# Stacked graph-attention layers with layer norms over sixteen 512-node graphs

A Trainium2 kernel in raw Bass, and a series of changes to it. Each change is traced through the code, then its result is given.

Five engines walk the same merged stage list `order`: first `program(0, None)`, then a loop of `program(t + 1, t)`, then the last back half, so the front half of one graph overlaps the back half of the graph before it. `pe` writes transposes and most products into one ring of `RING` = 3 PSUM banks per half; each job raises a `full` count on `pe` and a `drained` count on the engine that evacuates it, and `Count.wait` awaits `b * self.per_graph + n` of such a count. According to the Trainium skill, "TensorE: Matmul & The Clock Gate", matmuls start and complete in program order, so a raised `full` count vouches for all earlier `pe` work. Attention logits live in `Z`, which has two head slots per half: `dve` writes them, `act` exponentiates them in place and `pe` transposes them. `xtf` holds the front half's transposed input, then under the name `rz1` the reciprocal row sums of heads 1 to 8, and then those heads' normalised outputs.

## The inputs

The reference program's inputs, by name, type and shape:

~~~text
x: float32 [16, 512, 256]
adj: int32 [512, 512]
L0_gnn_W: float32 [256, 128]
L0_gnn_a: float32 [2, 128, 1]
L1_gnn_Wq: float32 [256, 256]
L1_gnn_bq: float32 [256]
L1_gnn_Wk: float32 [256, 256]
L1_gnn_bk: float32 [256]
L1_gnn_Wv: float32 [256, 256]
L1_gnn_bv: float32 [256]
L1_gnn_Wo: float32 [256, 256]
L1_gnn_bo: float32 [256]
L2_gnn_W: float32 [256, 256]
L2_gnn_a_src: float32 [256]
L2_gnn_a_dst: float32 [256]
L3_gnn_W_heads: float32 [4, 256, 256]
L3_gnn_a_heads: float32 [4, 512]
L3_gnn_W_out: float32 [1024, 256]
L3_gnn_a_out: float32 [512]
L3_gnn_w1: float32 [256, 256]
L3_gnn_b1: float32 [256]
L3_gnn_w2: float32 [256, 256]
L3_gnn_b2: float32 [256]
L3_gnn_ln_gamma: float32 [256]
L3_gnn_ln_beta: float32 [256]
~~~

## The kernel

This version passes the check below. Parts that the changes do not touch are left out, as marked.

~~~python
from contextlib import ExitStack
import concourse.bass as bass
from concourse import mybir
F32 = mybir.dt.float32
F32R = mybir.dt.float32r
BF16 = mybir.dt.bfloat16
I32 = mybir.dt.int32
ALU = mybir.AluOpType
ACT = mybir.ActivationFunctionType
P = 128
B, N, D = 16, 512, 256
T = N // P
K = D // P
O0 = D // 2
H1 = 8
DH = D // H1
H3 = 4
BANK = 512
RING = 3
FAR = float(2 ** 60)
EPS = 1e-5
SCALE = float(DH) ** -0.5
SLOPE = {"L0": 0.2, "L2": 0.2, "L3": 0.01}
F_HEADS, B_HEADS = H1 + 2, H3 + 1
# ... lines 25 to 47 left out
def banks(half, stage, h):
    if stage in ("scores", "ptrans"):
        return T
    if stage in ("fcols", "fbc"):
        return 1
    if stage == "wh":
        return 1 if (half, h) == ("f", 0) else 2
    if stage == "attn":
        return (1 if h == 0 else 2 if h == 9 else 0) if half == "f" else 2
    if stage == "zbc":
        return 2 if half == "f" else 1
    return {"xpose": 2, "qk": 4, "v": 2, "oproj": 2, "w1": 2, "w2": 2}.get(stage, 0)
WEIGHT = {"xpose": 2, "fcols": 1, "bias": 1, "fbc": 4, "wh": 3, "exp": 3, "ptrans": 2, "attn": 3,
          "norm": 4, "qk": 6, "v": 3, "scores": 2.5, "zbc": 1.5, "oproj": 3, "w1": 3, "w2": 3, "affine": 2,
          "addh": 0, "xbo": 0, "xbeta": 0, "store": 0}
def merged(front, back):
    placed = []
    for half, stages in (("f", front), ("b", back)):
        total = sum(WEIGHT[s] for s, _ in stages)
        at = 0.0
        for n, (s, h) in enumerate(stages):
            placed.append((at / total, half, n, s, h))
            at += WEIGHT[s]
    return [(half, s, h) for _, half, _, s, h in sorted(placed)]
def first_jobs(half, stages):
    at, first = 0, {}
    for s, h in stages:
        if banks(half, s, h):
            first[s, h] = at
            at += banks(half, s, h)
    return first, at
class Count:
    def __init__(self, sem, per_graph):
        self.sem, self.per_graph = sem, per_graph
        self.met = {}
    def wait(self, eng, b, n, rider=None):
        if isinstance(b, int):
            if b * self.per_graph + n:
                eng.wait_ge(self.sem, b * self.per_graph + n)
            return
        if self.met.get((id(eng), id(b)), (-1, b))[0] >= n:
            return
        self.met[id(eng), id(b)] = n, b
        value = b * self.per_graph + n
        if rider is not None:
            eng.lower_val(value)
            eng.wait_ge(*rider)
        eng.wait_ge(self.sem, value)
class Ring:
    def __init__(self, ctx, nc, half, stages):
        self.first, self.jobs = first_jobs(half, stages)
        self.bank = [ctx.enter_context(nc.psum_tensor(f"{half}_ring{k}", [P, BANK], F32)) for k in range(RING)]
        uses = [(self.jobs - k + RING - 1) // RING for k in range(RING)]
        self.full = [Count(ctx.enter_context(nc.semaphore(f"{half}_full{k}")), uses[k]) for k in range(RING)]
        self.drained = [Count(ctx.enter_context(nc.semaphore(f"{half}_drained{k}")), uses[k]) for k in range(RING)]
    def job(self, stage, h, n=0):
        return self.first[stage, h] + n
    def ps(self, job):
        return self.bank[job % RING]
    def claim(self, pe, b, job):
        self.drained[job % RING].wait(pe, b, job // RING)
    def filled(self, ins, job):
        ins.then_inc(self.full[job % RING].sem, 1)
    def await_full(self, eng, b, job, rider=None):
        self.full[job % RING].wait(eng, b, job // RING + 1, rider)
    def taken(self, ins, job):
        ins.then_inc(self.drained[job % RING].sem, 1)
    def await_taken(self, eng, b, job, rider=None):
        self.drained[job % RING].wait(eng, b, job // RING + 1, rider)
def graph_layers(nc, x, adj, w, out):
    ctx = ExitStack()
    with ctx:
        def sb(name, shape, dt=F32):
            return ctx.enter_context(nc.sbuf_tensor(name, shape, dt))
        def sem(name):
            return ctx.enter_context(nc.semaphore(name))
# ... lines 124 to 126 left out
        heads_out = [ctx.enter_context(nc.psum_tensor(f"heads_out{k}", [P, BANK], F32)) for k in range(K)]
        W0 = sb("W0", [P, K, O0])
        WQ, WK, WV, WO = (sb(n, [P, K, D]) for n in ("WQ", "WK", "WV", "WO"))
# ... lines 130 to 133 left out
        WA = sb("WA", [P, 40])
# ... lines 135 to 155 left out
        Z = {h: sb(f"Z{h}", [P, 2, T, N]) for h in "fb"}
        FC = {h: sb(f"FC{h}", [P, T, 8]) for h in "fb"}
        G = {h: sb(f"G{h}", [P, 2, T]) for h in "fb"}
        NG = {h: sb(f"NG{h}", [P, 2, T]) for h in "fb"}
        NM = {h: sb(f"NM{h}", [P, 2, T]) for h in "fb"}
        ZS = {h: sb(f"ZS{h}", [P, 2, T]) for h in "fb"}
        RZ = {h: sb(f"RZ{h}", [P, 2, T]) for h in "fb"}
        zs1 = sb("zs1", [P, T, H1])
        rz1 = xtf[:, :, :].rearrange("p k (a d) -> p (k a) d", a=K)
        ST = {h: sb(f"ST{h}", [P, T, 6]) for h in "fb"}
        MV = {h: sb(f"MV{h}", [P, T, 2]) for h in "fb"}
        VE = {h: sb(f"VE{h}", [P, T]) for h in "fb"}
        RS = {h: sb(f"RS{h}", [P, T]) for h in "fb"}
# ... lines 169 to 191 left out
        def logit_steps(half, h):
            if half == "b":
                return 3 * h
            return 0 if h == 0 else 3 + (h - 1)
        def zbuf(half, h):
            return Z[half][:, h % 2]
        def pt(half, h):
            return ptf[:, h % 2] if half == "f" else ptb[:, :, :]
        def last_user(half, h):
            return (0, h - 2) if h >= 2 else (-1, F_HEADS - 2 + h)
        def await_zbuf(eng, half, b, h):
            back, before = last_user(half, h)
            if back and half == "b":
                normed["b"].wait(eng, b, 0)
                return
            if back and isinstance(b, int) and b == 0:
                return
            r = ring[half]
            r.await_full(eng, b + back, r.job("ptrans", before, T - 1))
        def additive(half, h):
            return half == "b" or h in (0, 9)
        def slope(half, h):
            return SLOPE["L3"] if half == "b" else SLOPE["L0"]
        def wa_of(half, h):
            if half == "f":
                return WA[:, 0:4].rearrange("p (k c) -> p k c", k=K) if h == 0 else \
                    WA[:, 4:8].rearrange("p (k c) -> p k c", k=K)
            return WA[:, 8:24].rearrange("p (k c) -> p k c", k=K) if h == 0 else \
                WA[:, 24:40].rearrange("p (k c) -> p k c", k=H3 * K)
        def fcol(half, h, which):
            c = 2 * h if half == "b" and h < H3 else 0
            return FC[half][:, :, c + which:c + which + 1]
        order = merged(front_stages(), back_stages())
        rider = (s_adj, 16)
        block = ctx.enter_context(nc.Block())
        def stages_of(b_front, b_back):
            for half, stage, h in order:
                b = b_front if half == "f" else b_back
                if b is not None:
                    yield half, stage, h, b
        @block.sync
        def _(sp):
            zf = Z["f"][:, :, :, :].rearrange("p a t n -> p (a t n)")
            zb = Z["b"][:, :, :, :].rearrange("p a t n -> p (a t n)")
            sp.dma_start(x_in[:, :, :], x[0]).then_inc(x_loaded.sem, 16)
            sp.dma_start(zb[:, 0:T * N].bitcast(I32), adj).then_inc(s_adj, 16)
            loads = [(A0, "a0"), (A2, "a2"), (A3, "a3"), (A4, "a4"), (zf[:, 0:256], "w0t"), (zf[:, 256:768], "w2t"),
                     (zf[:, T * N:2 * T * N], "w3t"), (zb[:, T * N:2 * T * N], "w4t"),
# ... lines 240 to 243 left out
            for dst, name in loads:
                dst = dst[(slice(None),) * len(dst.shape)]
                sp.dma_start(dst, w[name]).then_inc(s_w, 16)
            def one(a, b):
                return a[bass.ds(b, 1)].rearrange("o p t d -> (o p) t d")
            def program(b_front, b_back):
                for half, stage, h, b in stages_of(b_front, b_back):
                    if (half, stage) == ("f", "v"):
                        fr.await_taken(sp, b, fr.job("qk", 1, 3), rider)
                        for r in range(4):
                            rows = slice(DH * r, DH * (r + 1))
                            done = stacked[r].sem
                            for q in range(2):
                                sp.dma_start(stack[0:DH, :, q, r, :].bitcast(F32),
                                             parts[rows, :, 1 + q]).then_inc(done, 16)
                            for g, first in ((1, 1), (2, 0)):
                                src = parts[rows].rearrange("p m (a c) n -> p c (m a) n", c=2)
                                sp.dma_start(stack[DH * g:DH * (g + 1), :, :, r, :]
                                             .rearrange("p m q n -> p (m q) n").bitcast(F32),
                                             src[:, first]).then_inc(done, 16)
                    if (half, stage, h) == ("f", "norm", 0) and not (isinstance(b, int) and b == B - 1):
                        normed["f"].wait(sp, b, T, rider)
                        src = x[b + 1] if isinstance(b, int) else one(x, b + 1)
                        sp.dma_start(x_in[:, :, :], src).then_inc(x_loaded.sem, 16)
                    if (half, stage) == ("b", "store"):
                        normed["b"].wait(sp, b, 2 * T, rider)
                        dst = out[b] if isinstance(b, int) else one(out, b)
                        sp.dma_start(dst, ob[:, :, :]).then_inc(stored.sem, 16)
            program(0, None)
            with sp.Fori(0, B - 2) as t:
                program(t + 1, t)
            program(B - 1, B - 2)
            program(None, B - 1)
            stored.wait(sp, B - 1, 16)
        @block.tensor
        def _(pe):
            pe.wait_ge(s_w, 16 * N_LOADS)
            pe.wait_ge(s_id, 3)
            zf = Z["f"][:, :, :, :].rearrange("p a t n -> p (a t n)")
            zb = Z["b"][:, :, :, :].rearrange("p a t n -> p (a t n)")
            w0t, w2t = zf[:, 0:256], zf[:, 256:768].rearrange("p (o f) -> p o f", o=K)
            w3t = zf[:, T * N:2 * T * N].rearrange("p (h o f) -> p h o f", h=H3, o=K)
            w4t = zb[:, T * N:2 * T * N].rearrange("p (o f) -> p o f", o=K)
            wa = heads_out[0]
            for k in range(K):
                fs = slice(k * P, (k + 1) * P)
                pe.matmul(wa[:, 2 * k:2 * k + 2], w0t[:, fs], A0[:, :], start=True, stop=True)
# ... lines 291 to 302 left out
            def turn(r, job, col, src):
                return pe.transpose(r.ps(job)[:, col:col + P], src, ident[:, :])
# ... lines 305 to 324 left out
            def input_ready(half, h, b):
                r = ring[half]
                if (half, h) == ("b", 4):
                    elu_done.wait(pe, b, H3)
                    return ht, H3 * K
                layer = {0: 0, 9: 2}.get(h, 1) if half == "f" else 0
                for k in range(K):
                    r.await_taken(pe, b, r.job("xpose", layer, k))
                return (xtf if half == "f" else xtb), K
# ... lines 334 to 345 left out
            def fbc(half, h, b):
                r = ring[half]
                r.await_taken(pe, b, r.job("fcols", 0 if half == "b" and h < H3 else h))
                job = r.job("fbc", h)
                r.claim(pe, b, job)
                for t in range(T):
                    last = turn(r, job, t * P, fcol(half, h, 1)[:, t, :].broadcast_to([P, P]))
                r.filled(last, job)
# ... lines 354 to 365 left out
                        else:
                            wt = W3[:, k, h, :] if h < H3 else W4[:, k, :]
                        last = pe.matmul(r.ps(job)[:, t % per * n:(t % per + 1) * n], src[:, k, t * P:(t + 1) * P], wt,
                                         start=k == 0, stop=k == tiles - 1)
                    if t % per == per - 1:
                        r.filled(last, job)
            def ptrans(half, h, b):
                r = ring[half]
                for t in range(T):
                    job = r.job("ptrans", h, t)
                    probs[half].wait(pe, b, T * h + t + 1)
                    r.claim(pe, b, job)
                    for j in range(T):
                        last = turn(r, job, j * P, zbuf(half, h)[:, t, j * P:(j + 1) * P])
                    r.filled(last, job)
            def turned_ready(half, h, b):
                r = ring[half]
                for t in range(T - RING, T):
                    r.await_taken(pe, b, r.job("ptrans", h, t))
            def attn(half, h, b):
                r = ring[half]
                turned_ready(half, h, b)
                if (half, h) == ("f", 0) or (half, h) == ("f", 9) or (half, h) == ("b", 4):
                    for n in range(banks(half, "wh", h)):
                        r.await_taken(pe, b, r.job("wh", h, n))
                    n = O0 if (half, h) == ("f", 0) else D
                    per = BANK // n
                    whs = whf if half == "f" else whb[:, 0]
                    for t in range(T):
                        job = r.job("attn", h, t // per)
                        if t % per == 0:
                            r.claim(pe, b, job)
                        for j in range(T):
                            last = pe.matmul(r.ps(job)[:, t % per * n:(t % per + 1) * n],
                                             pt(half, h)[:, j, t * P:(t + 1) * P], whs[:, j, 0:n],
                                             start=j == 0, stop=j == T - 1)
                        if t % per == per - 1:
                            r.filled(last, job)
                elif half == "f":
                    m, g = (h - 1) // 4, (h - 1) % 4
                    if h == 1:
                        for n in range(2):
                            r.await_taken(pe, b, r.job("v", 1, n))
                        o_ready.wait(pe, b, 0)
                    for j in range(T):
                        last = pe.matmul(heads_out[m][DH * g:DH * (g + 1), :], whf[:, j, DH * (h - 1):DH * h],
                                         pt(half, h)[:, j, :], start=j == 0, stop=j == T - 1)
                    last.then_inc(heads_done.sem, 1)
                else:
                    for n in range(2):
                        r.await_taken(pe, b, r.job("wh", h, n))
                    for k in range(K):
                        job = r.job("attn", h, k)
                        r.claim(pe, b, job)
                        for j in range(T):
                            last = pe.matmul(r.ps(job)[:, :], whb[:, h % 2, j, k * P:(k + 1) * P],
                                             pt(half, h)[:, j, :], start=j == 0, stop=j == T - 1)
                        r.filled(last, job)
# ... lines 424 to 440 left out
            def scores(h, b):
                m, g = (h - 1) // 4, (h - 1) % 4
                stacked[g].wait(pe, b, 64)
                for t in range(T):
                    job = fr.job("scores", h, t)
                    fr.claim(pe, b, job)
                    fr.filled(pe.matmul(fr.ps(job)[:, :], stack[0:3 * DH, m, 0, g, t * P:(t + 1) * P],
                                        stack[0:3 * DH, m, 1, g, :], start=True, stop=True), job)
            def project(r, stage, h, b, first, weights, src, ready):
                ready()
                for m in range(K):
                    job = r.job(stage, h, first + m)
                    r.claim(pe, b, job)
                    for k in range(K):
                        last = pe.matmul(r.ps(job)[:, :], weights[:, k, m * P:(m + 1) * P], src[:, k, :],
                                         start=k == 0, stop=k == K - 1)
                    r.filled(last, job)
            def project_nodes(r, stage, h, b, weights, src, ready):
                ready()
                for t in range(T):
                    job = r.job(stage, h, t // 2)
                    if t % 2 == 0:
                        r.claim(pe, b, job)
                    for k in range(K):
                        last = pe.matmul(r.ps(job)[:, t % 2 * D:(t % 2 + 1) * D], src[:, k, t * P:(t + 1) * P],
                                         weights[:, k, :], start=k == 0, stop=k == K - 1)
                    if t % 2 == 1:
                        r.filled(last, job)
            def program(b_front, b_back):
                for half, stage, h, b in stages_of(b_front, b_back):
                    if stage == "xpose":
                        xpose(half, h, b)
                    elif stage == "fcols":
                        fcols(half, h, b)
                    elif stage == "fbc":
                        fbc(half, h, b)
                    elif stage == "wh":
                        wh(half, h, b)
                    elif stage == "ptrans":
                        ptrans(half, h, b)
                    elif stage == "attn":
                        attn(half, h, b)
                    elif stage == "zbc":
                        zbc(half, h, b)
                    elif stage == "scores":
                        scores(h, b)
                    elif stage == "qk":
                        for i, weights in enumerate((WQ, WK)):
                            project(fr, "qk", 1, b, K * i, weights, xtf, lambda: input_ready("f", 1, b))
                    elif stage == "v":
                        project_nodes(fr, "v", 1, b, WV, xtf, lambda: None)
                    elif stage == "oproj":
                        project_nodes(fr, "oproj", 1, b, WO, xtf, lambda: o_ready.wait(pe, b, K))
                    elif stage == "w1":
                        project(bk, "w1", 4, b, 0, FF1, xtb,
                                lambda: [bk.await_taken(pe, b, bk.job("xpose", 4, k)) for k in range(K)])
                    elif stage == "w2":
                        project_nodes(bk, "w2", 4, b, FF2, ex[:, :].rearrange("p (k n) -> p k n", k=K),
                                      lambda: [bk.await_taken(pe, b, bk.job("w1", 4, k)) for k in range(K)])
            program(0, None)
            with pe.Fori(0, B - 1) as t:
                program(t + 1, t)
            program(None, B - 1)
        def evac(eng, copy, me, half, stage, h, b):
            r = ring[half]
            def take(job, dst, src=None):
                r.await_full(eng, b, job)
                r.taken(copy(dst, r.ps(job)[:, :] if src is None else src), job)
            if stage == "xpose":
                xt = xtf if half == "f" else xtb
                for k in range(K):
                    if me == ("act", "dve")[k]:
                        take(r.job("xpose", h, k), xt[:, k, :])
            elif stage == "fcols" and me == "act":
                n = wa_of(half, h).shape[2]
                take(r.job("fcols", h), FC[half][:, :, 0:n],
                     r.ps(r.job("fcols", h))[:, 0:T * n].rearrange("p (t c) -> p t c", t=T))
            elif stage == "wh":
                whs = whf if half == "f" else whb[:, h % 2]
                if (half, h) == ("f", 0):
                    if me == "act":
                        job = r.job("wh", 0)
                        take(job, whs[:, :, 0:O0], r.ps(job)[:, :].rearrange("p (t n) -> p t n", t=T))
                else:
                    for n in range(2):
                        if me == ("act", "dve")[n]:
                            job = r.job("wh", h, n)
                            take(job, whs[:, 2 * n:2 * n + 2, :], r.ps(job)[:, :].rearrange("p (t n) -> p t n", t=2))
            elif stage == "ptrans":
                for t in range(T):
                    mine = "dve" if (half == "f" and 1 <= h <= H1 and t % 2) or (additive(half, h) and t == 3) else "act"
                    if me == mine:
                        if (half, h) == ("f", 1):
                            for g in range(4):
                                stacked[g].wait(eng, b, 64)
                        job = r.job("ptrans", h, t)
                        take(job, pt(half, h)[:, :, t * P:(t + 1) * P],
                             r.ps(job)[:, :].rearrange("p (j i) -> p j i", j=T))
        @block.scalar
        def _(act):
            act.wait_ge(s_wa, 1)
            act.activation(WA[:, :], heads_out[0][:, 0:40], ACT.Copy).then_inc(s_wa, 1)
            act.wait_ge(s_w, 16 * N_LOADS)
            def copy(dst, src):
                return act.activation(dst, src, ACT.Copy)
            def exp(half, h, b):
                logits[half].wait(act, b, logit_steps(half, h) + (3 if additive(half, h) else 1))
                z = zbuf(half, h)
                for t in range(T):
                    total = ZS[half][:, h % 2, t:t + 1] if additive(half, h) else zs1[:, t, h - 1:h]
                    act.activation(z[:, t, :], z[:, t, :], ACT.Exp, bias=NM[half][:, h % 2, t:t + 1],
                                   scale=1.0 if additive(half, h) else SCALE,
                                   accum_out=total).then_inc(probs[half].sem, 1)
            def program(b_front, b_back):
                for half, stage, h, b in stages_of(b_front, b_back):
                    r = ring[half]
                    evac(act, copy, "act", half, stage, h, b)
                    if stage == "exp":
                        exp(half, h, b)
                    elif stage == "qk":
                        for n in range(2 * K):
                            i, m = divmod(n, K)
                            job = r.job("qk", 1, n)
                            r.await_full(act, b, job)
                            act.activation(parts[:, m, 1 + i, :].bitcast(F32R), r.ps(job)[:, :], ACT.Identity,
                                           bias=BQK[:, i, m:m + 1]).then_inc(high_part.sem, 1)
                    elif (half, stage) == ("f", "zbc"):
                        for m in range(K):
                            job = r.job("zbc", 1, m)
                            r.await_full(act, b, job)
                            r.taken(copy(rzbf[:, m, :], r.ps(job)[:, :]), job)
                    elif (half, stage) == ("b", "zbc"):
                        job = r.job("zbc", h)
                        r.await_full(act, b, job)
                        r.taken(copy(rzbb[:, :], r.ps(job)[:, :]), job)
                    elif (half, stage) == ("b", "attn"):
                        for k in range(K):
                            r.await_taken(act, b, r.job("attn", h, k))
                        act.activation(ex[:, :], pre[:, :], ACT.Exp).then_inc(ex_done.sem, 1)
                    elif stage == "w1":
                        for m in range(K):
                            job = r.job("w1", 4, m)
                            r.await_full(act, b, job)
                            r.taken(act.activation(ex[:, m * N:(m + 1) * N], r.ps(job)[:, :], ACT.Relu,
                                                   bias=B1[:, m:m + 1]), job)
            program(0, None)
            with act.Fori(0, B - 1) as t:
                program(t + 1, t)
            program(None, B - 1)
        @block.gpsimd
        def _(pool):
            pool.memset(ident[:, :], 0.0).then_inc(s_id, 1)
            pool.wait_ge(s_id, 1)
            pool.affine_select(out=ident[:, :], in_=ident[:, :], compare_op=ALU.not_equal, fill=1.0,
                               base=0, pattern=[[-1, P]], channel_multiplier=1).then_inc(s_id, 1)
            pool.memset(minus_half[:, :], -0.5).then_inc(s_id, 1)
            pool.wait_ge(s_id, 3)
            pool.wait_ge(s_wa, 1)
            pool.wait_ge(s_mask, 1)
            pool.wait_ge(s_w, 16 * N_LOADS)
            def row(v):
                return v[:, :].unsqueeze(1).broadcast_to([P, T, D])
            def program(b_front, b_back):
                for half, stage, h, b in stages_of(b_front, b_back):
                    r = ring[half]
                    if stage == "bias":
                        r.await_taken(pool, b, r.job("fcols", 0 if half == "b" and h < H3 else h))
                        await_zbuf(pool, half, b, h)
                        for t in range(T):
                            pool.tensor_tensor(zbuf(half, h)[:, t, :], mask[:, t, :],
                                               fcol(half, h, 0)[:, t, :].broadcast_to([P, N]),
                                               ALU.add).then_inc(biased[half].sem, 1)
                    elif stage == "addh":
                        r.await_taken(pool, b, r.job("wh", 0))
                        x_loaded.wait(pool, b, 16)
                        normed["f"].wait(pool, b, 0)
                        pool.tensor_tensor(yf[:, :, O0:D], x_in[:, :, O0:D], whf[:, :, 0:O0],
                                           ALU.add).then_inc(added["f"].sem, 1)
                    elif stage == "xbo":
                        normed["f"].wait(pool, b, T)
                        pool.tensor_tensor(yf[:, :, :], xf[:, :, :], row(BO), ALU.add).then_inc(added["f"].sem, 1)
                    elif stage == "xbeta":
                        normed["f"].wait(pool, b, 3 * T)
                        normed["b"].wait(pool, b, 0)
                        pool.tensor_tensor(xb[:, :, :], xf[:, :, :], row(BETA), ALU.add).then_inc(added["b"].sem, 1)
                    elif stage == "w2":
                        elu_done.wait(pool, b, B_HEADS)
                        pool.tensor_tensor(yb[:, :, :], ob[:, :, :], row(B2), ALU.add).then_inc(added["b"].sem, 1)
                    elif stage == "affine":
                        normed["b"].wait(pool, b, T)
                        pool.tensor_tensor(yb[:, :, :], ob[:, :, :], row(GAMMA), ALU.mult) \
                            .then_inc(added["b"].sem, 1)
                    elif stage == "norm":
                        n = h if half == "f" else h - 3
                        stats[half].wait(pool, b, 3 * n + 3)
                        pool.tensor_tensor(RS[half][:, :], VE[half][:, :], minus_half[:, :],
                                           ALU.pow).then_inc(rstd[half].sem, 1)
            program(0, None)
            with pool.Fori(0, B - 1) as t:
                program(t + 1, t)
            program(None, B - 1)
        @block.vector
        def _(dve):
            dve.wait_ge(s_adj, 16)
            zb = Z["b"][:, :, :, :].rearrange("p a t n -> p (a t n)")
            dve.tensor_scalar(mask[:, :, :].rearrange("p t n -> p (t n)"), zb[:, 0:T * N].bitcast(I32), FAR, -FAR,
                              ALU.mult, ALU.add).then_inc(s_mask, 1)
            dve.wait_ge(s_mask, 1)
            dve.wait_ge(s_w, 16 * N_LOADS)
            dve.wait_ge(s_wa, 2)
            def copy(dst, src):
                return dve.tensor_copy(dst, src)
            def maxima(half, h, b):
                r = ring[half]
                z, g, ng, nm = zbuf(half, h), G[half][:, h % 2], NG[half][:, h % 2], NM[half][:, h % 2]
                step = logit_steps(half, h)
                if additive(half, h):
                    job = r.job("fbc", h)
                    r.await_full(dve, b, job, rider)
                    for t in range(T):
                        index = (0 if h == 0 else 1) if half == "f" else h
                        biased[half].wait(dve, b, T * index + t + 1, rider)
                        last = dve.tensor_tensor_reduce(z[:, t, :], r.ps(job)[:, :], z[:, t, :], 1.0, -3e38,
                                                        ALU.add, ALU.max, g[:, t:t + 1])
                    r.taken(last, job)
                    r.await_taken(dve, b, job)
                    dve.tensor_scalar(ng, g, -1.0, None, ALU.mult).then_inc(logits[half].sem, 1)
                    flat = z.rearrange("p t n -> p (t n)")
                    dve.scalar_tensor_tensor(out=flat, in0=flat, scalar=slope(half, h), in1=flat,
                                             op0=ALU.mult, op1=ALU.max).then_inc(logits[half].sem, 1)
                    logits[half].wait(dve, b, step + 1)
                    dve.scalar_tensor_tensor(out=nm, in0=ng, scalar=slope(half, h), in1=ng,
                                             op0=ALU.mult, op1=ALU.min).then_inc(logits[half].sem, 1)
                else:
                    for t in range(T):
                        job = r.job("scores", h, t)
                        r.await_full(dve, b, job, rider)
                        r.taken(dve.tensor_tensor_reduce(z[:, t, :], r.ps(job)[:, :], mask[:, t, :], 1.0, -3e38,
                                                         ALU.add, ALU.max, g[:, t:t + 1]), job)
                    r.await_taken(dve, b, job)
                    dve.tensor_scalar(nm, g, -SCALE, None, ALU.mult).then_inc(logits[half].sem, 1)
            def recip(half, h, b):
                probs[half].wait(dve, b, T * h + T)
                if (half, h) == ("f", H1):
                    dve.reciprocal(rz1[:, :, :].rearrange("p t (h d) -> p (t h) d", h=H1),
                                   zs1[:, :, :].rearrange("p t h -> p (t h)").unsqueeze(2)
                                   .broadcast_to([P, T * H1, DH])).then_inc(recips["f"].sem, 1)
                else:
                    dve.reciprocal(RZ[half][:, h % 2, :], ZS[half][:, h % 2, :]).then_inc(recips[half].sem, 1)
            def elu(h, b, dst):
                ex_done.wait(dve, b, h + 1)
                dve.tensor_scalar(ex[:, :], ex[:, :], 1.0, -1.0, ALU.min, ALU.add).then_inc(elu_low.sem, 1)
                elu_low.wait(dve, b, h + 1)
                dve.tensor_tensor(dst, pre[:, :], ex[:, :], ALU.max).then_inc(elu_done.sem, 1)
            def attn(half, h, b):
                r = ring[half]
                if half == "f" and not additive(half, h):
                    return
                rz = RZ[half][:, h % 2]
                if half == "f":
                    recips["f"].wait(dve, b, 1 if h == 0 else 3)
                    n = O0 if h == 0 else D
                    per = BANK // n
                    src = x_in if h == 0 else xf
                    for t in range(T):
                        job = r.job("attn", h, t // per)
                        if t % per == 0:
                            r.await_full(dve, b, job)
                        last = dve.scalar_tensor_tensor(out=yf[:, t, 0:n], in0=r.ps(job)[:, t % per * n:(t % per + 1) * n],
                                                        scalar=rz[:, t:t + 1], in1=src[:, t, 0:n],
                                                        op0=ALU.mult, op1=ALU.add)
                        if t % per == per - 1:
                            r.taken(last, job)
                elif h < H3:
                    r.await_taken(dve, b, r.job("zbc", h))
                    for k in range(K):
                        job = r.job("attn", h, k)
                        r.await_full(dve, b, job)
                        r.taken(dve.tensor_tensor(pre[:, k * N:(k + 1) * N], r.ps(job)[:, :], rzbb[:, :], ALU.mult), job)
                    elu(h, b, ht[:, K * h:K * (h + 1), :].rearrange("p k n -> p (k n)"))
                else:
                    recips["b"].wait(dve, b, B_HEADS)
                    for t in range(T):
                        job = r.job("attn", h, t // 2)
                        if t % 2 == 0:
                            r.await_full(dve, b, job)
                        last = dve.tensor_scalar(pre[:, t * D:(t + 1) * D], r.ps(job)[:, t % 2 * D:(t % 2 + 1) * D],
                                                 rz[:, t:t + 1], None, ALU.mult)
                        if t % 2 == 1:
                            r.taken(last, job)
                    stored.wait(dve, b, 0)
                    elu(h, b, ob[:, :, :].rearrange("p t d -> p (t d)"))
            def norm(half, n, y, dst, b, ready):
# ... lines 734 to 736 left out
                last.then_inc(stats[half].sem, 1)
                stats[half].wait(dve, b, 3 * n + 1, rider)
                for t in range(T):
                    last = dve.bn_aggr(MV[half][:, t, :], ST[half][:, t, :])
                last.then_inc(stats[half].sem, 1)
                stats[half].wait(dve, b, 3 * n + 2)
                dve.tensor_scalar(VE[half][:, :], MV[half][:, :, 1], EPS, None, ALU.add).then_inc(stats[half].sem, 1)
                rstd[half].wait(dve, b, n + 1)
                for t in range(T):
                    dve.tensor_scalar(dst[:, t, :], y[:, t, :], MV[half][:, t, 0:1], RS[half][:, t:t + 1],
                                      ALU.subtract, ALU.mult).then_inc(normed[half].sem, 1)
            def program(b_front, b_back):
                for half, stage, h, b in stages_of(b_front, b_back):
# ... lines 750 to 760 left out
                            job = r.job("qk", 1, n)
                            high_part.wait(dve, b, n + 1)
                            r.taken(dve.scalar_tensor_tensor(
                                out=parts[:, m, 3 * i, :].bitcast(F32R), in0=r.ps(job)[:, :],
                                scalar=BQK[:, i, m:m + 1], in1=parts[:, m, 1 + i, :],
                                op0=ALU.add, op1=ALU.subtract), job)
                    elif stage == "v":
                        for n in range(2):
                            job = r.job("v", 1, n)
                            r.await_full(dve, b, job)
                            r.taken(dve.tensor_tensor(whf[:, 2 * n:2 * n + 2, :],
                                                      r.ps(job)[:, :].rearrange("p (t n) -> p t n", t=2),
                                                      BV[:, :].unsqueeze(1).broadcast_to([P, 2, D]), ALU.add), job)
                    elif (half, stage) == ("f", "zbc"):
                        heads_done.wait(dve, b, H1)
                        for m in range(K):
                            r.await_taken(dve, b, r.job("zbc", 1, m))
                        for m in range(K):
                            dve.tensor_tensor(xtf[:, m, :], heads_out[m][:, :], rzbf[:, m, :],
                                              ALU.mult).then_inc(o_ready.sem, 1)
                    elif stage == "oproj" or stage == "w2":
                        y = yf if stage == "oproj" else yb
                        added[half].wait(dve, b, 2)
                        for n in range(2):
                            job = r.job(stage, h, n)
                            r.await_full(dve, b, job)
                            r.taken(dve.tensor_tensor(y[:, 2 * n:2 * n + 2, :],
                                                      r.ps(job)[:, :].rearrange("p (t n) -> p t n", t=2),
                                                      y[:, 2 * n:2 * n + 2, :], ALU.add), job)
                    elif (half, stage) == ("f", "norm"):
                        def ready():
                            for job in {0: [r.job("attn", 0)], 1: [r.job("oproj", 1, k) for k in range(2)],
                                        2: [r.job("attn", 9, k) for k in range(2)]}[h]:
                                r.await_taken(dve, b, job)
                            if h == 0:
                                added["f"].wait(dve, b, 1)
                                if not isinstance(b, int):
                                    added["b"].wait(dve, b - 1, 1)
                                    bk.await_full(dve, b - 1, bk.job("xpose", 0, K - 1))
                        norm("f", h, yf, xf, b, ready)
                    elif (half, stage, h) == ("b", "norm", 3):
                        norm("b", 0, yb, ob, b,
                             lambda: [r.await_taken(dve, b, r.job("w2", 4, k)) for k in range(2)])
                    elif (half, stage, h) == ("b", "norm", 4):
                        norm("b", 1, yb, ob, b, lambda: summed.wait(dve, b, 1))
                    elif stage == "affine":
                        added["b"].wait(dve, b, 3)
                        dve.tensor_tensor(yb[:, :, :], yb[:, :, :], xb[:, :, :], ALU.add).then_inc(summed.sem, 1)
            program(0, None)
            with dve.Fori(0, B - 1) as t:
                program(t + 1, t)
            program(None, B - 1)
N_LOADS = 25
def kernel(**inputs):
    import numpy as np
    import concourse.bacc as bacc
    from concourse.bass_utils import run_bass_kernel_spmd as run
    a = {k: np.asarray(v) for k, v in inputs.items()}
    def tiles(m):
        return m.reshape(m.shape[0] // P, P, *m.shape[1:]).swapaxes(0, 1)
    def rows(v):
        return np.broadcast_to(v, (P, v.shape[0]))
    h0, w3, a3 = a["L0_gnn_a"], a["L3_gnn_W_heads"], a["L3_gnn_a_heads"]
    data = {
        "x": a["x"].reshape(B, T, P, D).swapaxes(1, 2), "adj": tiles(a["adj"]).reshape(P, T * N),
        "w0": tiles(a["L0_gnn_W"]), "w0t": a["L0_gnn_W"].T, "a0": h0[:, :, 0].T,
        "wq": tiles(a["L1_gnn_Wq"].T), "wk": tiles(a["L1_gnn_Wk"].T), "wv": tiles(a["L1_gnn_Wv"].T),
# ... lines 828 to 842 left out
    dram = {k: nc.dram_tensor(k + "_dram", v.shape, mybir.dt.from_np(v.dtype), kind="ExternalInput").ap()
            for k, v in data.items()}
    out = nc.dram_tensor("out_dram", (B, P, T, D), F32, kind="ExternalOutput").ap()
# ... lines 846 to 850 left out
~~~

## The check

Each version is built for the chip and then run in the instruction-level simulator with its race detector on. The run must end, and the outputs must be finite and agree with the reference within bounds. A version can fail by a data race (a PSUM bank conflict among them), a semaphore race, a deadlock, NaN or inf, wrong values, a read of memory that it has not written, or a refusal by the build. The simulator fills memory that was never written with NaN and refuses most reads of bytes that still belong to an earlier tile.

## Change 1, to the kernel above

~~~diff
--- before.py
+++ after.py
@@ -79,15 +79,11 @@
 class Count:
     def __init__(self, sem, per_graph):
         self.sem, self.per_graph = sem, per_graph
-        self.met = {}
     def wait(self, eng, b, n, rider=None):
         if isinstance(b, int):
             if b * self.per_graph + n:
                 eng.wait_ge(self.sem, b * self.per_graph + n)
             return
-        if self.met.get((id(eng), id(b)), (-1, b))[0] >= n:
-            return
-        self.met[id(eng), id(b)] = n, b
         value = b * self.per_graph + n
         if rider is not None:
             eng.lower_val(value)
@@ -380,7 +376,7 @@
                     r.filled(last, job)
             def turned_ready(half, h, b):
                 r = ring[half]
-                for t in range(T - RING, T):
+                for t in range(T):
                     r.await_taken(pe, b, r.job("ptrans", h, t))
             def attn(half, h, b):
                 r = ring[half]
@@ -672,9 +668,12 @@
                     dve.scalar_tensor_tensor(out=nm, in0=ng, scalar=slope(half, h), in1=ng,
                                              op0=ALU.mult, op1=ALU.min).then_inc(logits[half].sem, 1)
                 else:
+                    await_zbuf(dve, half, b, h)
                     for t in range(T):
                         job = r.job("scores", h, t)
-                        r.await_full(dve, b, job, rider)
+                        r.await_full(dve, b, job, rider if t else None)
+                        if t == 0:
+                            dve.wait_ge(*rider)
                         r.taken(dve.tensor_tensor_reduce(z[:, t, :], r.ps(job)[:, :], mask[:, t, :], 1.0, -3e38,
                                                          ALU.add, ALU.max, g[:, t:t + 1]), job)
                     r.await_taken(dve, b, job)
~~~

The change drops the `met` record, so every register-valued wait is issued, widens `turned_ready` to all `T` jobs, and has `maxima` call `await_zbuf` and place `rider` differently for the scores heads. Two things are to be checked: whether each wait now issued names a count its semaphore reaches, and whether the `ptrans` job awaited by `await_zbuf` can fill without later work from `dve`.

`met` was keyed by `(id(eng), id(b))` and returned only when the stored `n` was at least the new one. Each extra wait therefore repeats, on the same engine and graph, a count no higher than one awaited earlier in that trip, and `then_inc` only adds. In `turned_ready`, `ptrans` jobs 0 and 3 share a bank, so job 0 needs one drain fewer than job 3, which was awaited already. `rider` is `(s_adj, 16)`, awaited by the first line of `dve`. Every count is reached.

`last_user` names head `h - 2`, or head 9 of the graph before for `h` = 1. `Z` has two slots, and `pe` can claim the fourth `scores` bank only after `dve` drains the first, with the instruction that overwrites `z[:, 0, :]`. So that `ptrans` must precede `scores` of `h` on `pe`, or the passing kernel above would transpose overwritten logits. Matmuls complete in program order, so the `scores` job awaited next cannot be full before the `ptrans` job is. The added wait asks nothing more of `dve`.

Verdict: it passes the check.

Result: the version passed the check.

## Change 2, to the kernel above

~~~diff
--- before.py
+++ after.py
@@ -270,7 +270,8 @@
                         dst = out[b] if isinstance(b, int) else one(out, b)
                         sp.dma_start(dst, ob[:, :, :]).then_inc(stored.sem, 16)
             program(0, None)
-            with sp.Fori(0, B - 2) as t:
+            program(1, 0)
+            with sp.Fori(1, B - 2) as t:
                 program(t + 1, t)
             program(B - 1, B - 2)
             program(None, B - 1)
@@ -498,7 +499,8 @@
                         project_nodes(bk, "w2", 4, b, FF2, ex[:, :].rearrange("p (k n) -> p k n", k=K),
                                       lambda: [bk.await_taken(pe, b, bk.job("w1", 4, k)) for k in range(K)])
             program(0, None)
-            with pe.Fori(0, B - 1) as t:
+            program(1, 0)
+            with pe.Fori(1, B - 1) as t:
                 program(t + 1, t)
             program(None, B - 1)
         def evac(eng, copy, me, half, stage, h, b):
@@ -584,7 +586,8 @@
                             r.taken(act.activation(ex[:, m * N:(m + 1) * N], r.ps(job)[:, :], ACT.Relu,
                                                    bias=B1[:, m:m + 1]), job)
             program(0, None)
-            with act.Fori(0, B - 1) as t:
+            program(1, 0)
+            with act.Fori(1, B - 1) as t:
                 program(t + 1, t)
             program(None, B - 1)
         @block.gpsimd
@@ -636,7 +639,8 @@
                         pool.tensor_tensor(RS[half][:, :], VE[half][:, :], minus_half[:, :],
                                            ALU.pow).then_inc(rstd[half].sem, 1)
             program(0, None)
-            with pool.Fori(0, B - 1) as t:
+            program(1, 0)
+            with pool.Fori(1, B - 1) as t:
                 program(t + 1, t)
             program(None, B - 1)
         @block.vector
@@ -672,6 +676,7 @@
                     dve.scalar_tensor_tensor(out=nm, in0=ng, scalar=slope(half, h), in1=ng,
                                              op0=ALU.mult, op1=ALU.min).then_inc(logits[half].sem, 1)
                 else:
+                    await_zbuf(dve, half, b, h)
                     for t in range(T):
                         job = r.job("scores", h, t)
                         r.await_full(dve, b, job, rider)
@@ -807,7 +812,8 @@
                         added["b"].wait(dve, b, 3)
                         dve.tensor_tensor(yb[:, :, :], yb[:, :, :], xb[:, :, :], ALU.add).then_inc(summed.sem, 1)
             program(0, None)
-            with dve.Fori(0, B - 1) as t:
+            program(1, 0)
+            with dve.Fori(1, B - 1) as t:
                 program(t + 1, t)
             program(None, B - 1)
 N_LOADS = 25
~~~

The change unrolls `program(1, 0)` ahead of the loop on all five engines and adds `await_zbuf` to `maxima` for the scores heads. Two things are to be checked: whether graph 1's `norm` writes `xf` only after graph 0's `xbeta` and back `xpose` reads, given the `isinstance(b, int)` test in `ready`, and whether the `ptrans` job awaited by `await_zbuf` can always fill.

For `b` = 1, `isinstance(b, int)` skips both waits on graph 0. Back `xpose` job 1 is evacuated by `dve` itself, through `("act", "dve")[k]`. Every other back product needs that transpose, so it stands at position 0 of the back list, where `merged` sorts `"b"` ahead of `"f"`, so `dve` has awaited it before front `norm`. `xf` is written behind `rstd[half].wait(dve, b, n + 1)`, posted by `pool` in its `norm` stage. Loop trips hold that norm until `xbeta` posts `added["b"]`, so `pool` must reach `xbeta` first, or it would stand at `norm` waiting for `stats`. A Q7 core finishes one instruction before the next (the Trainium skill, "GPSIMD Engine Reference"), so `rstd` covers that read.

For `h` = 1 the user is head 9 of the graph before, issued by an earlier call or trip. Otherwise the user is head `h - 2`. Draining `scores` overwrites its slot, and the fourth bank needs such a drain, so in the list of the passing kernel its `ptrans` precedes `scores` on `pe`. The `scores` job awaited next cannot fill earlier; the new wait adds no dependence.

Verdict: it passes the check.

Result: the version passed the check.

## Change 3, on top of change 2

~~~diff
--- before.py
+++ after.py
@@ -270,8 +270,7 @@
                         dst = out[b] if isinstance(b, int) else one(out, b)
                         sp.dma_start(dst, ob[:, :, :]).then_inc(stored.sem, 16)
             program(0, None)
-            program(1, 0)
-            with sp.Fori(1, B - 2) as t:
+            with sp.Fori(0, B - 2) as t:
                 program(t + 1, t)
             program(B - 1, B - 2)
             program(None, B - 1)
@@ -676,7 +675,6 @@
                     dve.scalar_tensor_tensor(out=nm, in0=ng, scalar=slope(half, h), in1=ng,
                                              op0=ALU.mult, op1=ALU.min).then_inc(logits[half].sem, 1)
                 else:
-                    await_zbuf(dve, half, b, h)
                     for t in range(T):
                         job = r.job("scores", h, t)
                         r.await_full(dve, b, job, rider)
~~~

The change returns `sp` to a loop from 0 while the other engines keep the unrolled `program(1, 0)`, and removes `await_zbuf` from `maxima`. Two things are to be checked: whether `sp` still issues each graph's loads and stores once with the counts the other engines await, and whether `maxima` overwrites `zbuf` only after the `ptrans` reads of its last user.

`sp` runs `program(t + 1, t)` for `t` = 0 to 13. `x[0]` is loaded up front, `program(0, None)` fetches `x[1]`, the loop fetches `x[2]` to `x[15]`, and `program(B - 1, B - 2)` fetches none: 16 loads. The loop stores graphs 0 to 13 and the last two calls store 14 and 15. Each graph's `v` stage gives `stacked[r]` four DMAs of 16, the 64 in `stacked[g].wait(pe, b, 64)`. Both branches of `Count.wait` form `b * self.per_graph + n`, so `t + 1` at `t` = 0 yields the thresholds of the literal 1. The counts agree.

`maxima` writes `z[:, t, :]` behind `r.await_full` of `scores` job `t`. The slot's last user is head `h - 2`, or head 9 of the graph before. Claiming a fourth `scores` bank out of three needs a drain, and that drain overwrites the slot, so the user's `ptrans` must be listed ahead of `scores`. `pe` completes matmuls in program order; a full `scores` bank means that the slot has been read.

Verdict: it passes the check.

Result: the version passed the check.

## Change 4, on top of change 2

~~~diff
--- before.py
+++ after.py
@@ -499,8 +499,7 @@
                         project_nodes(bk, "w2", 4, b, FF2, ex[:, :].rearrange("p (k n) -> p k n", k=K),
                                       lambda: [bk.await_taken(pe, b, bk.job("w1", 4, k)) for k in range(K)])
             program(0, None)
-            program(1, 0)
-            with pe.Fori(1, B - 1) as t:
+            with pe.Fori(0, B - 1) as t:
                 program(t + 1, t)
             program(None, B - 1)
         def evac(eng, copy, me, half, stage, h, b):
@@ -676,7 +675,6 @@
                     dve.scalar_tensor_tensor(out=nm, in0=ng, scalar=slope(half, h), in1=ng,
                                              op0=ALU.mult, op1=ALU.min).then_inc(logits[half].sem, 1)
                 else:
-                    await_zbuf(dve, half, b, h)
                     for t in range(T):
                         job = r.job("scores", h, t)
                         r.await_full(dve, b, job, rider)
~~~

The change returns `pe` to a loop from 0 while the other engines keep the unrolled `program(1, 0)`, and removes `await_zbuf` from `maxima`. Two things are to be checked: whether the scores job awaited by `maxima` orders its write of `zbuf` after the last user's `ptrans` reads, and whether `pe`'s register-valued waits for graph 1 match the `full` and `drained` counts of the unrolled engines.

`zbuf` returns slot `h % 2`, so `maxima` for head `h` overwrites head `h - 2`, or for `h` = 1 head 9 of the graph before, which an earlier call or trip of `program` issued. `scores` uses four consecutive jobs on three banks: the fourth `claim` needs the first drained, by the very instruction that overwrites `z[:, 0, :]`. A working list thus has `ptrans` of `h - 2` ahead of `scores` of `h`. `pe` completes its matmuls in program order, so `r.await_full` on `scores` job 0 also covers those transposes.

`pe` makes 15 trips, `t` = 0 to 14; the other compute engines make the `program(1, 0)` call and 14 trips. Each covers the same 16 graphs. `filled` and `taken` add one per job whatever the type of `b`, and both branches of `Count.wait` compute `b * self.per_graph + n` from one `uses[k]`. At `t` = 0 the register values are 1 and 0, hence equal thresholds. A register wait for 0, omitted in the integer branch, holds at once.

Verdict: it passes the check.

Result: the version passed the check.

## Change 5, on top of change 4

~~~diff
--- before.py
+++ after.py
@@ -79,15 +79,11 @@
 class Count:
     def __init__(self, sem, per_graph):
         self.sem, self.per_graph = sem, per_graph
-        self.met = {}
     def wait(self, eng, b, n, rider=None):
         if isinstance(b, int):
             if b * self.per_graph + n:
                 eng.wait_ge(self.sem, b * self.per_graph + n)
             return
-        if self.met.get((id(eng), id(b)), (-1, b))[0] >= n:
-            return
-        self.met[id(eng), id(b)] = n, b
         value = b * self.per_graph + n
         if rider is not None:
             eng.lower_val(value)
@@ -381,7 +377,7 @@
                     r.filled(last, job)
             def turned_ready(half, h, b):
                 r = ring[half]
-                for t in range(T - RING, T):
+                for t in range(T):
                     r.await_taken(pe, b, r.job("ptrans", h, t))
             def attn(half, h, b):
                 r = ring[half]
@@ -778,7 +774,6 @@
                         heads_done.wait(dve, b, H1)
                         for m in range(K):
                             r.await_taken(dve, b, r.job("zbc", 1, m))
-                        for m in range(K):
                             dve.tensor_tensor(xtf[:, m, :], heads_out[m][:, :], rzbf[:, m, :],
                                               ALU.mult).then_inc(o_ready.sem, 1)
                     elif stage == "oproj" or stage == "w2":
~~~

The change drops the `met` record, widens `turned_ready` to all `T` jobs, and merges the two front `zbc` loops on `dve`. Two things are to be checked: whether `pe` has finished reading `rz1`, a view of `xtf`, for both `zbc` jobs before `dve` writes `xtf[:, 0, :]`, and whether every wait now repeated names a count that its semaphore reaches.

`recip` fills row `t` of `rz1` with eight heads of 32 columns, 256 in all, and `a=K` places rows 0 and 1 in `xtf[:, 0, :]`. `heads_out[1]` holds heads 5 to 8, so `zbc` job 1 has to turn columns 128 to 255 of every row; for rows 0 and 1 these are `xtf[:, 0, 128:256]` and `xtf[:, 0, 384:512]`. In the merged loop `dve` awaits the drain of job 0 and then writes all 512 columns of `xtf[:, 0, :]`. Job 1 comes next in the ring, in another bank, and its drain is awaited only on the second trip, after that write. With job 0 already in `rzbf[:, 0, :]`, `pe` may still have job 1's transposes ahead of it. Read and write of `xtf` are unordered, a data race already in graph 0.

The repeated waits are harmless: `met` skipped only counts no higher than one awaited for the same graph, and `then_inc` only adds. In `turned_ready`, job 0 shares a bank with job 3 and needs one drain fewer.

Verdict: it fails with a data race.

Result: the version failed with a data race.

~~~text
RaceCondition: Single-core race (core 0)
WRITE(xtf) without proper synchronization with prior op READ(xtf) which is PE instruction #319, but this WRITE is only synchronized with PE instructions through #318.
Prior Instruction I-695 :  PE Matmult wait:S[f_drained2]>=27 out=[dt.float32@f_ring2_set:[[512, 128], [1, 128]]] in=[dt.float32@ident_set:[[128, 128], [1, 128]], dt.float32@xtf_set+128:[[1024, 128], [1, 128]]] start_tensor_calc=True stop_tensor_calc=True is_transpose=True tile_size=(128, 128) tile_position=(0, 0) 
Current Instruction I-3902 : DVE TensorTensor wait:S[f_drained1]>=28 out=[dt.float32@xtf_set:[[1024, 128], [1, 512]]] in=[dt.float32@heads_out0_set:[[512, 128], [1, 512]], dt.float32@rzbf_set:[[1024, 128], [1, 512]]] op=AluOpType.mult  update:S[o_ready]++1
~~~

## Change 6, on top of change 2

~~~diff
--- before.py
+++ after.py
@@ -586,8 +586,7 @@
                             r.taken(act.activation(ex[:, m * N:(m + 1) * N], r.ps(job)[:, :], ACT.Relu,
                                                    bias=B1[:, m:m + 1]), job)
             program(0, None)
-            program(1, 0)
-            with act.Fori(1, B - 1) as t:
+            with act.Fori(0, B - 1) as t:
                 program(t + 1, t)
             program(None, B - 1)
         @block.gpsimd
@@ -676,7 +675,6 @@
                     dve.scalar_tensor_tensor(out=nm, in0=ng, scalar=slope(half, h), in1=ng,
                                              op0=ALU.mult, op1=ALU.min).then_inc(logits[half].sem, 1)
                 else:
-                    await_zbuf(dve, half, b, h)
                     for t in range(T):
                         job = r.job("scores", h, t)
                         r.await_full(dve, b, job, rider)
~~~

The change returns `act` to a loop from 0 while the other engines keep the unrolled `program(1, 0)`, and removes `await_zbuf` from `maxima`. Two things are to be checked: whether `act`'s register-valued waits and its `probs` and `drained` increments for graph 1 agree with the unrolled engines, and whether `maxima` writes `zbuf` only after `ptrans` has read its previous contents.

`exp` adds `T` = 4 to `probs` per head, 40 for the ten front heads, and `ptrans` awaits at most `T * h + t + 1` = 40. `dve` posts 3 + 8 + 3 = 14 front `logits` steps per graph, and `act` awaits at most 11 + 3. `r.taken` adds one per job. None of these increments depends on the type of `b`. Both branches of `Count.wait` form `b * self.per_graph + n`; at `t` = 0 the registers `t + 1` and `t` give 1 and 0, the values of `program(1, 0)`. `act` makes 15 trips, the other compute engines that call and 14 trips, so the counts agree.

`maxima` reuses the slot of head `h - 2`, or of head 9 in the graph before. Its first write drains `scores` job 0, and `pe` needs that drain to claim its fourth `scores` bank, so the list must have the old head's `ptrans` earlier on `pe`. Matmuls complete in program order, so the `full` count awaited by `r.await_full(dve, b, job, rider)` shows that the slot has been transposed.

Verdict: it passes the check.

Result: the version passed the check.
